# A change to a kernel

A Trainium2 kernel in raw Bass. Each change is traced through the code before it is run; then its result is given, and at the end why.

## The inputs

The reference program's inputs, by name, type and shape:

~~~text
x: float32 [1, 1024, 128]
ctx_1024: float32 [1, 6404, 128]
itok_BxS_0_255: int32 [1, 1024]
L0_attn_key_in: float32 [8, 256, 128]
L0_attn_value: float32 [8, 256, 128]
L0_attn_qkv_w: float32 [384, 128]
L0_attn_qkv_b: float32 [384]
L0_attn_off_w: float32 [32, 128]
L0_attn_lin2_w: float32 [1, 32]
L0_attn_lin2_b: float32 [1]
L0_xattn_Wqkv: float32 [4, 384, 128]
L0_xattn_bqkv: float32 [4, 384]
L0_xattn_Wo: float32 [4, 128, 128]
L0_xattn_bo: float32 [4, 128]
L0_xattn_Wq_c: float32 [4, 128, 128]
L0_xattn_Wkv_c: float32 [4, 256, 128]
L0_xattn_Wo_c: float32 [4, 128, 128]
L0_xattn_Wg: float32 [4, 512, 128]
L0_xattn_Wu: float32 [4, 512, 128]
L0_xattn_Wd: float32 [4, 128, 512]
L0_xattn_n1: float32 [4, 128]
L0_xattn_n2: float32 [4, 128]
L0_xattn_n3: float32 [4, 128]
L0_xattn_nf: float32 [128]
L0_ffn_Wr: float32 [128, 8]
L0_ffn_br: float32 [8]
L0_ffn_W1: float32 [8, 128, 512]
L0_ffn_b1: float32 [8, 512]
L0_ffn_W2: float32 [8, 512, 128]
L0_ffn_b2: float32 [8, 128]
~~~

## The kernel

This version passes the check below. Parts that the changes do not touch are left out, as marked.

~~~python
from contextlib import ExitStack
import numpy as np
import concourse.bass as bass
from concourse import mybir
ALU = mybir.AluOpType
ACT = mybir.ActivationFunctionType
F32 = mybir.dt.float32
BF16 = mybir.dt.bfloat16
I32 = mybir.dt.int32
AX_X = mybir.AxisListType.X
P = 128
T = 1024
D = 128
NT = T // P
CH = 512
NCH = T // CH
TPC = CH // P
WINDOWS = (4, 16, 64, 32)
WH = len(WINDOWS)
WD = D // WH
LAYERS = 4
LN_EXP = "natural_log_exp_and_others"
H = 16
HD = D // H
QUADS = H // 4
# ... lines 26 to 31 left out
FT = F // P
# ... lines 33 to 35 left out
E = 8
# ... lines 37 to 39 left out
MT = MF // P
# ... lines 41 to 46 left out
C_ID, C_MEAN, C_MASKT, C_MASKQ, C_NEGI, C_HM, C_REL = 0, 128, 256, 384, 512, 640, 644
# ... lines 48 to 52 left out
WA_QK, WA_V, WA_BV, WA_SM = 0, 4 * D, 5 * D, 6 * D
# ... lines 54 to 59 left out
WW_Q, WW_K, WW_V, WW_BV, WW_OFF, WW_SM = 0, D, 2 * D, 3 * D, 4 * D, 4 * D + WD
WW_COLS = 4 * D + WD + 4
# ... lines 62 to 64 left out
def attention_steps():
    maxima = []
    for u, (g, c) in enumerate(UNITS):
        mine = []
        for t in range(TPC * c, TPC * (c + 1)):
# ... lines 70 to 72 left out
            width = P * (t % TPC + 1)
# ... lines 74 to 84 left out
    for u, (g, c) in enumerate(UNITS):
        blocks = TPC * (c + 1)
# ... lines 87 to 98 left out
    while maxima or products or outs:
# ... lines 100 to 106 left out
        if products:
# ... lines 108 to 111 left out
            else:
                diag = 0.7 if q[3] >= TPC * UNITS[q[2]][1] else 0.0
# ... lines 114 to 149 left out
def build(nc, x_t, seg_row, seg_col, consts, tables, win_w, mem_t, layer_a, layer_b, router, w1, w2,
# ... lines 151 to 154 left out
    with ctx:
        ps = ctx.enter_context(nc.psum_tensor("ps", [P, 8, CH], F32))
# ... lines 157 to 160 left out
        mask_q = sb("mask_q", [P, P], BF16)
        neg_i = sb("neg_i", [P, P], BF16)
        ident, mean_w = con[:, C_ID:C_ID + P], con[:, C_MEAN:C_MEAN + P]
        head_mask = con[:, C_HM:C_HM + WH]
        rel = con[:, C_REL:C_REL + T]
# ... lines 166 to 187 left out
        max_q = sb("max_q", [P, 2, 4, TPC])
        max_f = sb("max_f", [P, 2, 4, TPC])
        max_s = sb("max_s", [4 * TPC, P])
        max_p = sb("max_p", [4 * TPC, 2, 3, P], BF16)
# ... lines 192 to 197 left out
        def sem(name):
            if name not in names:
                names[name] = pool[len(names)]
            return names[name]
# ... lines 202 to 213 left out
        def chain(eng, name):
            s, n = sem(name), [0]
            def link(ins):
                n[0] += 1
                ins.then_inc(s, 1)
                eng.wait_ge(s, n[0])
            return link
        def chunk(c):
            return slice(c * CH, (c + 1) * CH)
        def tile(t):
            return slice(t * P, (t + 1) * P)
        def norm(tag, src, dst, layer, eps, weight=None, made=None, order=range(NCH)):
            centred, squared, mean_ps, var_ps = (
                sem(tag + x) for x in ("_centred", "_squared", "_mean_ps", "_var_ps"))
            logged, root, ready = (sem(tag + x) for x in ("_logged", "_root", "_ready"))
            x = cen if layer else src
            def on_pe(pe):
                if layer:
                    for i, c in enumerate(order):
# ... lines 233 to 236 left out
                for i, c in enumerate(order):
# ... lines 238 to 240 left out
            def on_act(act):
                for i, c in enumerate(order):
# ... lines 243 to 247 left out
                for i, c in enumerate(order):
                    act.wait_ge(var_ps, i + 1)
                    nc.scalar.activation(rs[:, chunk(c)], ps[:, 6 + c, :], ACT.Ln,
                                         bias=eps).then_inc(logged, 1)
                    act.wait_ge(logged, i + 1)
                    nc.scalar.activation(rs[:, chunk(c)], rs[:, chunk(c)], ACT.Exp,
                                         scale=-0.5).then_inc(root, 1)
            def on_dve(dve):
                if layer:
                    for i, c in enumerate(order):
# ... lines 258 to 261 left out
                for i, c in enumerate(order):
                    dve.wait_ge(root, i + 1)
                    if weight is None:
                        nc.vector.tensor_tensor(dst[:, chunk(c)], x[:, chunk(c)], rs[:, chunk(c)],
                                                ALU.mult).then_inc(ready, 1)
                    else:
                        nc.vector.scalar_tensor_tensor(dst[:, chunk(c)], x[:, chunk(c)], weight,
                                                       rs[:, chunk(c)], ALU.mult, ALU.mult).then_inc(ready, 1)
            return (on_pe, on_act, on_dve, ready) if dst is not None else (on_pe, on_act, root)
        def load_phase(win):
            with phase() as block:
                got, cast = sem("got"), sem("cast")
                @block.sync
                def _(sp):
                    sp.dma_start(x_res[:, :], x_t).then_inc(got, 16)
                    sp.dma_start(con[:, :], consts).then_inc(got, 16)
                    sp.dma_start(win[:, :], win_w).then_inc(loaded, 16)
# ... lines 279 to 295 left out
                def _(dve):
# ... lines 297 to 299 left out
                    nc.vector.tensor_copy(mask_q[:, :], con[:, C_MASKQ:C_MASKQ + P])
                    nc.vector.tensor_copy(neg_i[:, :], con[:, C_NEGI:C_NEGI + P])
            end_phase()
        def segments(v, link):
            v.wait_ge(loaded, 16 * 10)
            link(nc.vector.tensor_copy(seg_q[:, :], seg_i))
            for t in range(NT):
                nc.vector.tensor_scalar(mask_near[:, t, :], tab[:, R_IOTA:R_IOTA + NEAR],
                                        seg_q[:, t:t + 1], NEG, ALU.is_gt, ALU.mult)
# ... lines 309 to 311 left out
            link(nc.vector.tensor_scalar(flag[:, 2:3], flag[:, 0:1], float(NEAR - 1), None, ALU.is_gt))
# ... lines 313 to 315 left out
        def window_phase(win):
            q_m = [big[:, 2 * T * i:2 * T * (i + 1)].bitcast(F32) for i in range(WH)]
            k_t = big[:, 8 * T:10 * T].bitcast(F32)
            v_n = big[:, 10 * T:12 * T].bitcast(F32).rearrange("p (t d) -> p t d", t=NT)
            relu = big[:, 12 * T:14 * T].bitcast(F32)
            prob_q = [big[:, 14 * T + 2 * T * i:16 * T + 2 * T * i].bitcast(F32) for i in range(3)]
            hide = [big[:, (20 + i) * T:(21 + i) * T] for i in range(3)]
            off = big[0:WD, 24 * T:26 * T].bitcast(F32)
            more = parts[:, :, :, :].rearrange("p a b t -> p (a b t)").bitcast(F32).rearrange("p (g n) -> p g n", n=CH)
            more2 = o_n[:, :, :].rearrange("p a b -> p (a b)").rearrange("p (g n) -> p g n", n=CH)
            prob_t = ([prob[:, i // 2, i % 2, :] for i in range(8)] + [more[:, i, :] for i in range(6)]
                      + [more2[:, i, :] for i in range(2)])
            slots = len(prob_t)
            dx = sb("dx", [P, 1 + WH, NT])
            bq_m = sb("bq_m", [P, WH])
            wmax = sb("wmax", [P, 2, WH * NT])
            wbias = sb("wbias", [P, WH * NT])
            wsum = sb("wsum", [P, WH * NT])
            wrec = sb("wrec", [P, WH * NT])
            scale = 2.0 / float(np.sqrt(T))
            units = [(t, i) for t in range(NT) for i in range(WH)]
            with phase() as block:
# ... lines 338 to 344 stand in the diff
                    w = NT - t
                    for b in range(0, w, 4):
                        groups.append((len(groups), n, b, min(4, w - b)))
                by_unit = {n: [g for g in groups if g[1] == n] for n in range(len(units))}
                @block.tensor
                def _(pe):
# ... lines 351 to 379 stand in the diff
                            bank = ps[:, 2 * (n % 2) + b // CH, 0:nn]
                            nc.tensor.matmul(bank, q_m[i][:, tile(t)], k_t[:, t * P + b:t * P + b + nn],
                                             start=True, stop=False)
                            mm = nc.tensor.matmul(bank, neg_i[:, :], hide[n % 3][:, b:b + nn],
                                                  start=False, stop=True)
                        mm.then_inc(s_ps, 1)
                    def turn(n):
                        pe.wait_ge(p_n, n + 1)
                        for g, _, b, cnt in by_unit[n]:
                            if g >= 2:
                                pe.wait_ge(pt_ok, g - 1)
                            for k in range(cnt):
                                mm = nc.tensor.transpose(ps[:, 4 + g % 2, tile(k)],
                                                         prob_q[n % 3][:, tile(b + k)], ident)
                            mm.then_inc(pt_ps, 1)
                    def values(t):
                        if t >= 2:
                            pe.wait_ge(o_ok, t - 1)
                        mine = [by_unit[WH * t + i] for i in range(WH)]
                        pe.wait_ge(pt_ok, mine[-1][-1][0] + 1)
                        for b in range(NT - t):
                            for i in range(WH):
                                g = mine[i][b // 4][0]
                                mm = nc.tensor.matmul(ps[i * WD:(i + 1) * WD, 6 + t % 2, 0:P],
                                                      v_n[:, t + b, i * WD:(i + 1) * WD],
                                                      prob_t[g % slots][:, tile(b % 4)],
# ... lines 406 to 412 stand in the diff
                    for n in range(len(units) + 1):
                        if n + 2 < len(units):
                            scores(n + 2)
                        if n < len(units):
                            turn(n)
                        if n >= WH and n % WH == 0:
                            values(n // WH - 1)
# ... lines 420 to 444 stand in the diff
                    act.wait_ge(z_ps, 1)
                    nc.scalar.activation(dx[:, 0, :], ps[:, 6, 0:NT], ACT.Sigmoid,
                                         bias=win[:, WW_SM + 3:WW_SM + 4]).then_inc(z_ps, 1)
                    nc.scalar.preload_act_table_set(LN_EXP)
                    def exps(n):
                        t, i = units[n]
                        w = T - t * P
                        act.wait_ge(m_ok, n + 1)
                        if n >= 3:
                            act.wait_ge(pt_ps, by_unit[n - 3][-1][0] + 1)
                        if w > CH:
                            src = ps[:, 2 * (n % 2):2 * (n % 2) + 2, :].rearrange("p a b -> p (a b)")[:, 0:w]
                        else:
                            src = ps[:, 2 * (n % 2), 0:w]
                        nc.scalar.activation(prob_q[n % 3][:, 0:w], src, ACT.Exp, bias=wbias[:, n:n + 1],
                                             scale=scale, accum_out=wsum[:, n:n + 1]).then_inc(p_ok, 1)
                    def take(n):
                        for g, _, b, cnt in by_unit[n]:
                            act.wait_ge(pt_ps, g + 1)
                            if g >= slots:
                                act.wait_ge(o_ps, groups[g - slots][1] // WH + 1)
                            nc.scalar.copy(prob_t[g % slots][:, 0:cnt * P], ps[:, 4 + g % 2, 0:cnt * P]
                                           ).then_inc(pt_ok, 1)
                    for n in range(len(units) + 1):
                        if n < len(units):
                            exps(n)
                        if n >= 1:
                            take(n - 1)
                @block.vector
                def _(dve):
                    link = chain(dve, "dve_step")
                    norm_dve(dve)
# ... lines 477 to 496 stand in the diff
                        dve.wait_ge(s_ps, n + 1)
                        if w > CH:
                            src = ps[:, 2 * (n % 2):2 * (n % 2) + 2, :].rearrange("p a b -> p (a b)")[:, 0:w]
                        else:
                            src = ps[:, 2 * (n % 2), 0:w]
                        link(nc.vector.tensor_reduce(wmax[:, 0, n:n + 1], src, AX_X, ALU.max))
                        nc.vector.tensor_scalar(wbias[:, n:n + 1], wmax[:, 0, n:n + 1], -scale, None,
                                                ALU.mult).then_inc(m_ok, 1)
                    def normalise(n):
                        t, i = units[n]
                        w = T - t * P
                        dve.wait_ge(p_ok, n + 1)
                        link(nc.vector.reciprocal(wrec[:, n:n + 1], wsum[:, n:n + 1]))
                        nc.vector.tensor_scalar(prob_q[n % 3][:, 0:w], prob_q[n % 3][:, 0:w], wrec[:, n:n + 1],
                                                None, ALU.mult).then_inc(p_n, 1)
                    def add_out(t):
                        dve.wait_ge(o_ps, t + 1)
                        nc.vector.tensor_tensor(x_res[:, tile(t)], x_res[:, tile(t)], ps[:, 6 + t % 2, 0:P],
                                                ALU.add).then_inc(o_ok, 1)
# ... lines 516 to 521 stand in the diff
                            add_out((n - 6) // WH)
                    add_out(NT - 1)
            end_phase()
        def self_attention_phase(layer):
            steps = attention_steps()
            scale = HD ** -0.5
            heads = [slice(4 * g, 4 * g + 4) for g in range(QUADS)]
            closed = [s[1] for s in steps if s[0] == "value" and s[4]]
            out_n = {s[2]: s[1] for s in steps if s[0] == "outT"}
            diagonal = [s[1] for s in steps if s[0] == "value" and s[3] >= TPC * UNITS[s[2]][1]]
            with phase() as block:
                wb_ok, proj, roped, took = sem("wb_ok"), sem("proj"), sem("roped"), sem("took")
                part1, part2, part3 = sem("part1"), sem("part2"), sem("part3")
                rest = sem("rest")
                spread = [sem(f"spread{c}") for c in range(NCH)]
                v_ps, v_ok = sem("v_ps"), sem("v_ok")
                ring_in, ring_out = sem("ring_in"), sem("ring_out")
                max_ok = sem("max_ok")
                max_split = sem("max_split")
                max_rows = [sem(f"max_rows{u % 2}") for u in range(len(UNITS))]
                score_in, prob_ok, value_ok = sem("score_in"), sem("prob_ok"), sem("value_ok")
                ot_ok = sem("ot_ok")
                causal_ok = sem("causal_ok")
                turned, taken, made = sem("turned"), sem("taken"), sem("made")
# ... lines 546 to 549 left out
                def _(sp):
                    sp.dma_start(wb[:, :], layer_b[bass.ds(layer, 1), :, :].rearrange("a p n -> (a p) n")
                                 ).then_inc(wb_ok, 16)
                    for c in range(NCH):
                        for want, ready in enumerate((part1, part2, part3)):
# ... lines 555 to 560 left out
                    for u, (g, c) in enumerate(UNITS):
# ... lines 562 to 567 left out
                def _(pe):
                    norm_pe(pe)
                    for c in range(NCH):
                        pe.wait_ge(h_ok, c + 1)
                        for i in range(4):
                            nc.tensor.matmul(ps[:, 4 * c + i, :], wa[:, WA_QK + i * D:WA_QK + (i + 1) * D],
                                             h[:, chunk(c)], start=True, stop=True).then_inc(proj, 1)
                    for c in range(NCH):
                        pe.wait_ge(took, 4)
                        for t in range(TPC):
                            mm = nc.tensor.matmul(ps[:, c, tile(t)], h[:, tile(TPC * c + t)],
# ... lines 579 to 582 left out
                    def turn_output(c):
                        pe.wait_ge(prob_ok, 2 * closed[-1] + 2)
                        pe.wait_ge(ring_out, max(n for u, n in out_n.items() if UNITS[u][1] == c) + 1)
                        for t in range(TPC):
                            mm = nc.tensor.transpose(ps[:, turn_bank[c], tile(t)], o_n[:, TPC * c + t, :],
# ... lines 588 to 590 left out
                    for s in steps:
# ... lines 592 to 597 left out
                        if s[0] == "max":
                            t, parts_, full = s[3:]
                            if c not in ready:
                                pe.wait_ge(spread[c], 16 * 2 * SLOTS)
                                ready.add(c)
                            for j, k0, width, col in parts_:
                                mm = nc.tensor.matmul(ps[:, bank, col:col + width],
                                                      q_x[0:MAX_ROW, c, 4 * g + j, tile(t % TPC)],
# ... lines 606 to 608 left out
                                if not full:
                                    mm = nc.tensor.matmul(ps[:, bank, col + width - P:col + width], id_b[:, :],
                                                          mask_q[:, :], start=False, stop=True)
                            mm.then_inc(ring_in, 1)
                        elif s[0] == "maxT":
                            pe.wait_ge(max_ok, u + 1)
                            nc.tensor.transpose(ps[0:4 * TPC, bank, 0:P],
                                                max_q[:, u % 2, :, :].rearrange("p j t -> p (j t)"), ident
                                                ).then_inc(ring_in, 1)
                        elif s[0] == "outT":
# ... lines 619 to 621 left out
                            for t in range(TPC):
                                mm = nc.tensor.transpose(ps[:, bank, tile(t)], o_t[:, tile(t)], ident)
                            mm.then_inc(ring_in, 1)
                        elif s[0] == "score":
# ... lines 626 to 633 left out
                            for i in range(2):
                                j = 4 * g + 2 * pair + i
                                bank = ps[:, 3 + 2 * (m % 2) + i, 0:width]
                                mm = nc.tensor.matmul(bank, k_x[0:KROWS, kb // TPC, j, tile(kb % TPC)],
# ... lines 638 to 640 left out
                        else:
# ... lines 642 to 644 left out
                            if kb >= TPC * c:
# ... lines 646 to 658 left out
                    for i, c in enumerate((1, 0)):
# ... lines 660 to 665 left out
                def _(act):
# ... lines 667 to 677 left out
                    for s in steps:
                        if s[0] == "score":
# ... lines 680 to 686 left out
                            nc.scalar.activation(prob[:, 2 * (item % 2) + pair, :, 0:width],
                                                 ps[:, b:b + 2, 0:width], ACT.Exp, scale=scale
# ... lines 689 to 695 left out
                    for i, c in enumerate((1, 0)):
# ... lines 697 to 699 left out
                def _(pool_):
# ... lines 701 to 706 left out
                    for s in steps:
                        if s[0] == "score" and s[4] >= TPC * UNITS[s[3]][1]:
# ... lines 709 to 714 left out
                def _(dve):
                    link = chain(dve, "dve_step")
                    norm_dve(dve)
                    def rope(n):
                        c, i = n // 2, n % 2
                        dve.wait_ge(proj, 4 * c + 2 * i + 2)
                        b = wa[:, WA_SM + SM_BQ + 2 * i:WA_SM + SM_BQ + 2 * i + 1]
                        br = wa[:, WA_SM + SM_BQ + 2 * i + 1:WA_SM + SM_BQ + 2 * i + 2]
                        nc.vector.scalar_tensor_tensor(tmp[:, 0, :], ps[:, 4 * c + 2 * i, :], b,
                                                       cos_t[:, chunk(c)], ALU.add, ALU.mult
                                                       ).then_inc(took, 1)
                        nc.vector.scalar_tensor_tensor(tmp[:, 1, :], ps[:, 4 * c + 2 * i + 1, :], br,
                                                       sin_t[:, chunk(c)], ALU.add, ALU.mult
                                                       ).then_inc(took, 1)
                        dve.wait_ge(took, 2 * n + 2)
                        nc.vector.tensor_tensor(qk[:, i, chunk(c)], tmp[:, 0, :], tmp[:, 1, :],
                                                ALU.add).then_inc(roped, 1)
# ... lines 732 to 742 left out
                    bv = wa[:, WA_BV:WA_BV + D].rearrange("p (h d) -> p h d", h=H).unsqueeze(1).broadcast_to([P, TPC, H, HD])
                    for c in range(NCH):
                        dve.wait_ge(v_ps, c + 1)
                        nc.vector.tensor_tensor(v_aug[:, TPC * c:TPC * (c + 1), :, 0:HD],
                                                ps[:, c, :].rearrange("p (t h d) -> p t h d", t=TPC, h=H), bv,
                                                ALU.add).then_inc(v_ok, 1)
                    for s in steps:
# ... lines 750 to 754 left out
                        if s[0] == "max":
# ... lines 756 to 759 left out
                            nc.vector.tensor_reduce(dst[:, u % 2, j0:j0 + len(parts_), t % TPC], src, AX_X,
                                                    ALU.max).then_inc(ring_out, 1)
                            if t % TPC == TPC - 1 and not full and j0 + len(parts_) == 4:
# ... lines 763 to 766 left out
                        elif s[0] == "maxT":
                            if u >= 2:
                                dve.wait_ge(max_rows[u - 2], 48 * (u // 2))
                            src = ps[0:4 * TPC, bank, 0:P]
                            part = [max_p[:, u % 2, k, :] for k in range(3)]
                            link(nc.vector.tensor_scalar(part[0], src, -1.0, None, ALU.mult))
                            nc.vector.scalar_tensor_tensor(max_s[:, :], src, -1.0, part[0],
                                                           ALU.mult, ALU.subtract).then_inc(ring_out, 1)
# ... lines 775 to 778 left out
                        elif s[0] == "outT":
                            src = ps[:, bank, :].rearrange("p (t j d) -> p t j d", t=TPC, j=4)
                            link(nc.vector.reciprocal(den[:, :, :], src[:, :, :, HD]))
                            dst = o_n[:, TPC * c:TPC * (c + 1), 4 * g * HD:4 * (g + 1) * HD].rearrange(
                                "p t (j d) -> p t j d", j=4)
                            nc.vector.tensor_tensor(dst, src[:, :, :, 0:HD],
                                                    den[:, :, :].unsqueeze(3).broadcast_to([P, TPC, 4, HD]),
                                                    ALU.mult).then_inc(ring_out, 1)
                            dve.wait_ge(ring_out, n + 1)
                    dve.wait_ge(wb_ok, 16)
                    for col, n, weight in ((WB_QC, D, SM_N2), (WB_G, 2 * F, SM_N3)):
                        nc.vector.tensor_scalar(wb[:, col:col + n], wb[:, col:col + n],
                                                wb[:, WB_SM + weight:WB_SM + weight + 1], None, ALU.mult)
                    for i, c in enumerate((1, 0)):
                        dve.wait_ge(made, i + 1)
                        nc.vector.scalar_tensor_tensor(x_dec[:, chunk(c)], ps[:, made_bank[c], :],
                                                       wb[:, WB_SM + SM_BO:WB_SM + SM_BO + 1],
                                                       x_dec[:, chunk(c)], ALU.add, ALU.add)
            end_phase()
        def linear_phase(src_n, weight, bias):
            with phase() as block:
                turned, taken, made = sem("turned"), sem("taken"), sem("made")
                @block.tensor
                def _(pe):
                    for c in range(NCH):
                        for t in range(TPC):
                            mm = nc.tensor.transpose(ps[:, c, tile(t)], src_n[:, TPC * c + t, :], ident)
# ... lines 806 to 816 left out
                def _(dve):
                    for c in range(NCH):
                        dve.wait_ge(made, c + 1)
                        if bias is None:
                            nc.vector.tensor_tensor(x_dec[:, chunk(c)], x_dec[:, chunk(c)], ps[:, 2 + c, :], ALU.add)
                        else:
                            nc.vector.scalar_tensor_tensor(x_dec[:, chunk(c)], ps[:, 2 + c, :], bias,
                                                           x_dec[:, chunk(c)], ALU.add, ALU.add)
# ... lines 825 to 832 left out
        def near_phase():
# ... lines 834 to 837 left out
            with phase() as block:
                q_ps, q_ok, kv_ps = sem("q_ps"), sem("q_ok"), sem("kv_ps")
                k_ok, v_ok, d_ok = sem("k_ok"), sem("v_ok"), sem("d_ok")
                sums_q = [den[:, :, :].rearrange("p a b -> p (a b)"), max_f[:, 0, :, :].rearrange("p a b -> p (a b)")]
                s_ps, s_out, e_ok, n_ok = sem("s_ps"), sem("s_out"), sem("e_ok"), sem("n_ok")
                t_ps, t_ok, o_ps = sem("t_ps"), sem("t_ok"), sem("o_ps")
                norm_pe, norm_act, rs_ok = norm("norm", x_dec, None, False, eps6)
                @block.tensor
                def _(pe):
# ... lines 847 to 857 left out
                    def scores(t):
# ... lines 859 to 862 left out
                        nc.tensor.matmul(ps[:, t % 2, :].rearrange("p (h k) -> p h k", h=H), id_b[:, :],
                                         mask_near[:, t, :].unsqueeze(1).broadcast_to([P, H, NEAR]),
                                         start=False, stop=True).then_inc(s_ps, 1)
# ... lines 866 to 872 left out
                    def values(t):
                        pe.wait_ge(t_ok, t + 1)
                        for g in range(QUADS):
                            mm = nc.tensor.matmul(ps[:, 4 + t // TPC, tile(t % TPC)], v_bd[:, g, :],
# ... lines 877 to 892 left out
                def _(act):
                    norm_act(act)
                    def exps(t):
                        act.wait_ge(s_out, t + 1)
                        nc.scalar.activation(e_q[t % 3], e_q[t % 3], ACT.Exp, scale=cross_scale).then_inc(e_ok, 1)
# ... lines 898 to 907 left out
                    for c in range(NCH):
                        act.wait_ge(o_ps, TPC * (c + 1))
                        nc.scalar.copy(o_d[:, chunk(c)], ps[:, 4 + c, :]).then_inc(t_ok, 1)
                @block.gpsimd
                def _(pool_):
                    for t in range(NT):
                        pool_.wait_ge(d_ok, t + 1)
                        e3 = e_q[t % 3].rearrange("p (h k) -> p h k", h=H)
                        nc.gpsimd.tensor_tensor(e3, e3, sums_q[t % 2].unsqueeze(2).broadcast_to([P, H, NEAR]),
                                                ALU.mult).then_inc(n_ok, 1)
                @block.vector
                def _(dve):
# ... lines 920 to 922 left out
                    nc.vector.tensor_tensor(k_bd[:, 0:H * NEAR].rearrange("p (h k) -> p h k", h=H),
                                            k_sb.unsqueeze(1).broadcast_to([P, H, NEAR]),
                                            tab[:, R_HM16:R_HM16 + H].unsqueeze(2).broadcast_to([P, H, NEAR]),
                                            ALU.mult).then_inc(k_ok, 1)
                    nc.vector.tensor_tensor(v_bd, ps[:, 3, 0:D].unsqueeze(1).broadcast_to([P, QUADS, D]),
                                            tab[:, R_VMASK:R_VMASK + QUADS * D].rearrange("p (g n) -> p g n", g=QUADS),
                                            ALU.mult).then_inc(v_ok, 1)
                    for c in range(NCH):
                        dve.wait_ge(q_ps, c + 1)
                        dve.wait_ge(rs_ok, c + 1)
                        nc.vector.tensor_tensor(qc[:, chunk(c)], ps[:, c, :], rs[:, chunk(c)], ALU.mult
                                                ).then_inc(q_ok, 1)
                    def shift(t):
                        dve.wait_ge(s_ps, t + 1)
# ... lines 937 to 941 left out
                        nc.vector.tensor_tensor(e_q[t % 3].rearrange("p (h k) -> p h k", h=H), s3,
                                                m.unsqueeze(2).broadcast_to([P, H, NEAR]),
                                                ALU.subtract).then_inc(s_out, 1)
                    def sums(t):
# ... lines 946 to 949 left out
                        link(nc.vector.tensor_reduce(sums_q[t % 2], e3, AX_X, ALU.add))
# ... lines 951 to 956 left out
                    for c in range(NCH):
                        dve.wait_ge(o_ps, NT + c + 1)
                        nc.vector.tensor_tensor(x_dec[:, chunk(c)], x_dec[:, chunk(c)], ps[:, 6 + c, :], ALU.add)
            end_phase()
        def feed_forward_phase(layer):
# ... lines 962 to 964 left out
            units = [(c, f) for c in range(NCH) for f in range(FT)]
            with phase() as block:
                wa_ok, up, scaled, silu, hid_ok, down = (
                    sem(x) for x in ("wa_ok", "up", "scaled", "silu", "hid_ok", "down"))
# ... lines 969 to 975 left out
                def _(pe):
                    norm_pe(pe)
                    def ups(n):
                        c, f = units[n]
# ... lines 980 to 986 left out
                    def downs(n):
                        c, f = units[n]
# ... lines 989 to 993 left out
                    for n in range(len(units) + 2):
# ... lines 995 to 1006 left out
                def _(dve):
                    def scale(n):
# ... lines 1009 to 1012 left out
                        for i, dst in enumerate((gate[n % 3], up_n[n % 3])):
                            dve.wait_ge(up, 2 * n + 1 + i)
                            nc.vector.tensor_tensor(dst, ps[:, 2 * (n % 3) + i, :], rs[:, chunk(c)],
                                                    ALU.mult).then_inc(scaled, 1)
                    for n in range(len(units) + 1):
                        if n < len(units):
                            scale(n)
                        if n:
# ... lines 1021 to 1023 left out
                            nc.vector.tensor_tensor(hid[:, f, chunk(c)], gate[(n - 1) % 3], up_n[(n - 1) % 3],
                                                    ALU.mult).then_inc(hid_ok, 1)
# ... lines 1026 to 1029 left out
        def far_path():
# ... lines 1031 to 1035 left out
            hide = h[:, 0:P]
# ... lines 1037 to 1044 left out
            def start():
                with phase() as block:
                    q_ps = sem("q_ps")
# ... lines 1048 to 1074 left out
            def block_phase(kb, sums):
                units = [(t, g) for t in range(NT) for g in range(QUADS)]
                with phase() as block:
                    mem_ok, kv_ps, kv_ok, hide_ok = (sem(x) for x in ("mem_ok", "kv_ps", "kv_ok", "hide_ok"))
                    s_ps, s_out, e_ok, t_ps, t_ok, o_ps, o_out = (
                        sem(x) for x in ("s_ps", "s_out", "e_ok", "t_ps", "t_ok", "o_ps", "o_out"))
# ... lines 1081 to 1085 left out
                    def _(pe):
# ... lines 1087 to 1092 left out
                        for n, (t, g) in enumerate(units):
                            pe.wait_ge(hide_ok, t + 1)
# ... lines 1095 to 1098 left out
                            nc.tensor.matmul(ps[:, 2, :].rearrange("p (j k) -> p j k", j=4), id_b[:, :],
                                             hide_b.unsqueeze(1).broadcast_to([P, 4, KEYS]), start=False,
                                             stop=True).then_inc(s_ps, 1)
# ... lines 1102 to 1112 left out
                            for j in range(4):
                                col = (4 * g + j) * HD
# ... lines 1115 to 1118 left out
                    def _(act):
                        if sums:
                            for n in range(len(units)):
                                act.wait_ge(s_out, n + 1)
                                nc.scalar.activation(e_far, e_far, ACT.Exp, scale=cross_scale).then_inc(e_ok, 1)
# ... lines 1124 to 1128 left out
                    def _(dve):
# ... lines 1130 to 1140 left out
                        for n, (t, g) in enumerate(units):
                            if g == 0:
# ... lines 1143 to 1146 left out
                                if n:
                                    dve.wait_ge(s_ps, n)
                                nc.vector.tensor_scalar(hide_b, hide, NEG, None, ALU.mult).then_inc(hide_ok, 1)
                            dve.wait_ge(s_ps, n + 1)
# ... lines 1151 to 1166 left out
                            if g == QUADS - 1:
                                dve.wait_ge(o_ps, n + 1)
                                nc.vector.tensor_tensor(o_n[:, t, :], o_n[:, t, :], ps[:, 4, 0:D],
                                                        ALU.add).then_inc(o_out, 1)
# ... lines 1171 to 1195 left out
        units = [(c, e, f) for c in range(NCH) for e in range(E) for f in range(MT)]
        EARLY = 16
        early_h = big[:, 16 * T:32 * T].bitcast(F32).rearrange("p (n t) -> p n t", n=EARLY)
        def route_phase():
            small = cen[:, 0:14 * NT * E].rearrange("p (n t e) -> p n t e", n=14, t=NT)
            prob_e, best, cand, one1, one2, rest, chosen, gates_s, gates_f, r1 = (small[:, i] for i in range(10))
            col = lambda i: small[:, 10, i, :]
# ... lines 1203 to 1215 left out
            with phase() as block:
                l_ps, l_ok, e_ok = sem("l_ps"), sem("l_ok"), sem("e_ok")
                added, up, silu = sem("added"), sem("up"), sem("silu")
                norm_pe, norm_act, norm_dve, n_ok = norm("norm", x_dec, h, False, eps6, nf_col[:, 0:1])
                ln_pe, ln_act, ln_dve, h_ok = norm("ln", x_res, h, True, eps5, None, added)
                got = sem("got")
                parts_ok, t_ps, t_ok, r_ps, r_out = (sem(x) for x in ("parts_ok", "t_ps", "t_ok", "r_ps", "r_out"))
                g_ok, gt_ps = sem("g_ok"), sem("gt_ps")
# ... lines 1224 to 1276 left out
                def _(act):
# ... lines 1278 to 1281 left out
                    for n in range(EARLY):
                        c, e, f = units[n]
                        act.wait_ge(up, n + 1)
                        col = RT_B1 + e * MT + f
                        nc.scalar.activation(early_h[:, n, :], ps[:, 4 + n % 4, :], ACT.Silu,
                                             bias=rt[:, col:col + 1]).then_inc(silu, 1)
                @block.vector
                def _(dve):
# ... lines 1290 to 1292 left out
                    for c in range(NCH):
                        dve.wait_ge(n_ok, c + 1)
                        nc.vector.tensor_tensor(x_res[:, chunk(c)], x_res[:, chunk(c)], h[:, chunk(c)],
                                                ALU.add).then_inc(added, 1)
# ... lines 1297 to 1372 left out
        def experts_phase():
            act_h = [early_h[:, n, :] if n < EARLY else prob[:, n % 3, 0, :] for n in range(len(units))]
            gated = [prob[:, i, 1, :] for i in range(3)]
            with phase() as block:
                up, gate_ps, gate_used, silu, hid_ok, down, done, stored = (
                    sem(x) for x in ("up", "gate_ps", "gate_used", "silu", "hid_ok", "down", "done", "stored"))
# ... lines 1379 to 1416 left out
                def _(act):
                    for n in range(EARLY, len(units)):
# ... lines 1419 to 1422 left out
                        col = RT_B1 + e * MT + f
# ... lines 1424 to 1426 left out
                def _(dve):
                    for n, (c, e, f) in enumerate(units):
# ... lines 1429 to 1433 left out
                        nc.vector.tensor_tensor(gated[n % 3], act_h[n], ps[:, 3 + (n // MT) % 2, :],
                                                ALU.mult).then_inc(hid_ok, 1)
                        if e == E - 1 and f == MT - 1:
                            dve.wait_ge(down, n + 1)
                            nc.vector.tensor_tensor(x_res[:, chunk(c)], x_res[:, chunk(c)], ps[:, 6 + c, :],
                                                    ALU.add).then_inc(done, 1)
            end_phase()
        def decoder_input_phase():
            with phase() as block:
                filled = sem("filled")
# ... lines 1444 to 1461 left out
        win = wb[:, 0:WW_COLS]
# ... lines 1463 to 1512 left out
def layout(v):
    a = {k: np.asarray(x) for k, x in v.items()}
    con, tab = constants()
    col = lambda x: np.asarray(x).reshape(-1, 1)
    wide = lambda x: np.broadcast_to(np.asarray(x).reshape(1, -1), (P, np.size(x)))
    win = np.zeros((P, WW_COLS), np.float32)
# ... lines 1519 to 1568 left out
~~~

## The check

Each version is built for the chip and then run in the instruction-level simulator with its race detector on. The run must end, and the outputs must be finite and agree with the reference within bounds. A version can fail by a data race, a semaphore race, a deadlock, NaN or inf, wrong values, a read of memory that it has not written, or a refusal by the build. The simulator fills memory that was never written with NaN and refuses most reads of bytes that still belong to an earlier tile. The race detector takes semaphore waits and drains, with what follows from them, as order. Queue order serves between TensorE's matmuls and transposes, except in the row-tile case below; on another engine it does not order a compute instruction's write after an earlier compute instruction's read, whatever the distance. It also counts as data races, when nothing orders them, two engines on one PSUM bank and 32-partition quadrant, reads included; two matmuls from different row tiles of one tiling mode into one bank and quadrant; and two Pool instructions in which different Q7 cores both read or both write the same 16 partitions, the cores being counted from each operand's start partition. A wait on an engine's compute instruction covers its earlier compute instructions. Most reads of SBUF or PSUM bytes last written under another tensor's name are refused, padding included.

## Change 1, to the kernel above

~~~diff
--- before.py
+++ after.py
@@ -338,7 +338,8 @@
                 proj, proj_out = sem("proj"), sem("proj_out")
                 relu_ok, off_ps, off_ok, z_ps, dx_ok = (sem(x) for x in ("relu_ok", "off_ps", "off_ok", "z_ps", "dx_ok"))
                 norm_pe, norm_act, norm_dve, h_ok = norm("norm", x_res, h, True, eps5)
-                hide_ok, s_ps, p_ok, p_n = sem("hide_ok"), sem("s_ps"), sem("p_ok"), sem("p_n")
+                hide_ok = [sem("hide_even"), sem("hide_odd")]
+                s_ps, p_ok, p_n = sem("s_ps"), sem("p_ok"), sem("p_n")
                 m_ok, pt_ps, pt_ok, o_ps, o_ok = (sem(x) for x in ("m_ok", "pt_ps", "pt_ok", "o_ps", "o_ok"))
                 groups = []
                 for n, (t, i) in enumerate(units):
@@ -351,29 +352,35 @@
                     norm_pe(pe)
                     pe.wait_ge(h_ok, NCH)
                     pe.wait_ge(loaded, 16 * 10)
-                    for j, col in enumerate((WW_K, WW_Q)):
+                    def project(j, col):
                         for c in range(NCH):
                             nc.tensor.matmul(ps[:, 2 * j + c, :], win[:, col:col + D], h[:, chunk(c)],
                                              start=True, stop=True).then_inc(proj, 1)
-                    for c in range(NCH):
-                        for t in range(TPC):
-                            mm = nc.tensor.matmul(ps[:, 4 + c, tile(t)], h[:, tile(TPC * c + t)],
-                                                  win[:, WW_V:WW_V + D], start=True, stop=True)
-                        mm.then_inc(proj, 1)
+                    project(0, WW_K)
                     for c in range(NCH):
                         pe.wait_ge(relu_ok, c + 1)
                         nc.tensor.matmul(ps[0:WD, 6 + c, :], win[:, WW_OFF:WW_OFF + WD], relu[:, chunk(c)],
                                          start=True, stop=True).then_inc(off_ps, 1)
+                    project(1, WW_Q)
                     pe.wait_ge(off_ok, NCH)
                     for t in range(NT):
                         mm = nc.tensor.matmul(ps[:, 6, t:t + 1], off[:, tile(t)],
                                               win[0:WD, WW_SM + 2:WW_SM + 3], start=True, stop=True)
                     mm.then_inc(z_ps, 1)
+                    for c in range(NCH):
+                        for t in range(TPC):
+                            mm = nc.tensor.matmul(ps[:, 4 + c, tile(t)], h[:, tile(TPC * c + t)],
+                                                  win[:, WW_V:WW_V + D], start=True, stop=True)
+                        mm.then_inc(proj, 1)
                     def scores(n):
                         t, i = units[n]
+                        if t == 0:
+                            pe.wait_ge(proj_out, (2, 3, 6, 7)[i])
+                        if n == 1:
+                            pe.wait_ge(proj_out, 7)
                         if n >= 2:
                             pe.wait_ge(p_ok, n - 1)
-                        pe.wait_ge(hide_ok, n + 1)
+                        pe.wait_ge(hide_ok[n % 2], n // 2 + 1)
                         w = T - t * P
                         for b in range(0, w, CH):
                             nn = min(CH, w - b)
@@ -406,7 +413,6 @@
                                                       start=(b == 0), stop=(b == NT - t - 1),
                                                       tile_position=(0, i * WD))
                         mm.then_inc(o_ps, 1)
-                    pe.wait_ge(proj_out, 7)
                     pe.wait_ge(dx_ok, 1)
                     scores(0)
                     scores(1)
@@ -420,25 +426,19 @@
                 @block.gpsimd
                 def _(pool_):
                     pool_.wait_ge(dx_ok, 1)
-                    for n, (t, i) in enumerate(units):
+                    for n in range(1, len(units), 2):
+                        t, i = units[n]
                         w = T - t * P
                         if n >= 3:
                             pool_.wait_ge(s_ps, n - 2)
                         nc.gpsimd.tensor_scalar(hide[n % 3][:, 0:w], rel[:, 0:w], dx[:, 1 + i, t:t + 1], None,
-                                                ALU.is_gt).then_inc(hide_ok, 1)
+                                                ALU.is_gt).then_inc(hide_ok[1], 1)
                 @block.scalar
                 def _(act):
                     norm_act(act)
                     for c in range(NCH):
                         act.wait_ge(h_ok, c + 1)
                         nc.scalar.activation(relu[:, chunk(c)], h[:, chunk(c)], ACT.Relu).then_inc(relu_ok, 1)
-                    act.wait_ge(proj, 4)
-                    act.wait_ge(proj_out, 1)
-                    for i in range(WH):
-                        for c in range(NCH):
-                            ins = nc.scalar.activation(q_m[i][:, chunk(c)], ps[:, 2 + c, :], ACT.Identity,
-                                                       bias=bq_m[:, i:i + 1], scale=head_mask[:, i:i + 1])
-                        ins.then_inc(proj_out, 1)
                     act.wait_ge(off_ps, NCH)
                     for c in range(NCH):
                         ins = nc.scalar.copy(off[:, chunk(c)], ps[0:WD, 6 + c, :]).then_inc(off_ok, 1)
@@ -477,20 +477,36 @@
                     segments(dve, link)
                     link(nc.vector.tensor_scalar(bq_m[:, :], head_mask, win[:, WW_SM:WW_SM + 1], None, ALU.mult))
                     dve.wait_ge(proj, 2)
-                    link(nc.vector.tensor_scalar(k_t[:, :], ps[:, 0:2, :].rearrange("p a b -> p (a b)"),
-                                                 win[:, WW_SM + 1:WW_SM + 2], None, ALU.add))
-                    nc.vector.tensor_copy(bq_m[:, :], bq_m[:, :]).then_inc(proj_out, 1)
-                    dve.wait_ge(proj, 6)
-                    bv = win[:, WW_BV:WW_BV + D].unsqueeze(1).broadcast_to([P, TPC, D])
-                    for c in range(NCH):
-                        nc.vector.tensor_tensor(v_n[:, TPC * c:TPC * (c + 1), :],
-                                                ps[:, 4 + c, :].rearrange("p (t d) -> p t d", t=TPC), bv,
-                                                ALU.add).then_inc(proj_out, 1)
+                    nc.vector.tensor_scalar(k_t[:, :], ps[:, 0:2, :].rearrange("p a b -> p (a b)"),
+                                            win[:, WW_SM + 1:WW_SM + 2], None, ALU.add).then_inc(proj_out, 1)
+                    def mask_q(i):
+                        nc.vector.tensor_scalar(q_m[i][:, :], ps[:, 2:4, :].rearrange("p a b -> p (a b)"),
+                                                head_mask[:, i:i + 1], bq_m[:, i:i + 1], ALU.mult, ALU.add
+                                                ).then_inc(proj_out, 1)
+                    dve.wait_ge(proj, 4)
+                    mask_q(0)
                     dve.wait_ge(z_ps, 2)
                     for i in range(WH):
                         link(nc.vector.tensor_scalar(dx[:, 1 + i, :], dx[:, 0, :], float(T), float(WINDOWS[i]),
                                                      ALU.mult, ALU.add))
                     nc.vector.tensor_copy(dx[:, 0, :], dx[:, 1, :]).then_inc(dx_ok, 1)
+                    def hide_keys(n):
+                        t, i = units[n]
+                        w = T - t * P
+                        if n >= 3:
+                            dve.wait_ge(s_ps, n - 2)
+                        nc.vector.tensor_scalar(hide[n % 3][:, 0:w], rel[:, 0:w], dx[:, 1 + i, t:t + 1], None,
+                                                ALU.is_gt).then_inc(hide_ok[0], 1)
+                    hide_keys(0)
+                    mask_q(1)
+                    dve.wait_ge(proj, 6)
+                    bv = win[:, WW_BV:WW_BV + D].unsqueeze(1).broadcast_to([P, TPC, D])
+                    for c in range(NCH):
+                        nc.vector.tensor_tensor(v_n[:, TPC * c:TPC * (c + 1), :],
+                                                ps[:, 4 + c, :].rearrange("p (t d) -> p t d", t=TPC), bv,
+                                                ALU.add).then_inc(proj_out, 1)
+                    mask_q(2)
+                    mask_q(3)
                     def maxima(n):
                         t, i = units[n]
                         w = T - t * P
@@ -516,6 +532,8 @@
                     for n in range(len(units) + 1):
                         if n < len(units):
                             maxima(n)
+                        if n % 2 == 0 and n + 2 < len(units):
+                            hide_keys(n + 2)
                         if n >= 1:
                             normalise(n - 1)
                         if n >= 6 and (n - 6) % WH == 0:
~~~

### Trace

1. Hunks in order.
   - Semaphores: `hide_ok` becomes a list of two, `hide_even` and `hide_odd`.
   - TensorE: K projection (banks 0, 1), then the offset matmuls (6, 7), Q projection (2, 3), z (bank 6), V (4, 5). `scores` gains waits on `proj_out` and waits on `hide_ok[n % 2]`.
   - TensorE: the single `pe.wait_ge(proj_out, 7)` goes.
   - Pool: makes only odd `hide` tiles.
   - ScalarE: the `q_m` activations and their two waits go.
   - VectorE: `k_t` increments `proj_out` itself; `mask_q(i)` writes `q_m`; `hide_keys` makes even tiles; the V add moves.
   - VectorE loop: `hide_keys(n + 2)` after `maxima(n)` for even n.

2. `proj` counts. K gives 1, 2; Q gives 3, 4; V gives 5, 6. VectorE reads banks 0, 1 after `dve.wait_ge(proj, 2)`, banks 2, 3 after `proj, 4`, banks 4, 5 after `proj, 6`. Each threshold matches the new issue order, and TensorE matmuls complete in program order by the Trainium skill's TensorE page. Only TensorE increments it.

3. `proj_out` counts. All increments are now on VectorE: `k_t` 1, `mask_q(0)` 2, `mask_q(1)` 3, v_n for c=0 4, c=1 5, `mask_q(2)` 6, `mask_q(3)` 7. The waits are `(2, 3, 6, 7)[i]`: unit 0 at 2 has `k_t` and `q_m[0]`; unit 1 at 3 has `q_m[1]`; unit 2 at 6 has `q_m[2]`; unit 3 at 7 has `q_m[3]`. Units with t ≥ 1 come after unit 3 on the same queue. With a single incrementing engine no other increment can meet these waits.

4. Does `scores(1)` overwrite the Q projection while VectorE still reads it? `scores(1)` writes banks `2 * (1 % 2) + b // CH`, that is 2 and 3, and the last `mask_q` reads them. The line `if n == 1: pe.wait_ge(proj_out, 7)` covers all four reads. `scores(0)` writes banks 0, 1, whose only reader so far is `k_t`; `proj_out` 2 covers it. While `mask_q(1..3)` read banks 2, 3, TensorE writes 0, 1: different banks, no collision.

5. Other banks. `turn(0)` writes banks 4 and 5 and comes after `scores(1)`, hence after 7, hence after both v_n reads of banks 4, 5. z writes bank 6 after `pe.wait_ge(off_ok, NCH)`, that is after both ScalarE copies out of 6 and 7. The sigmoid reads bank 6 while TensorE writes V into 4, 5. `values(0)` writes bank 6 after `dx_ok`, which follows `z_ps` 2, incremented by the sigmoid. Q projection into 2, 3 runs beside ScalarE's reads of 6, 7. No pair shares a bank. The z matmuls have K = 32; V goes to other banks, and bank 6 is next written behind those semaphores.

6. Can the reordered start deadlock? TensorE: K, then `relu_ok` 1 and 2. ScalarE increments it after `h_ok` alone, its wait on `proj` being gone. Then the offset matmuls, Q, `off_ok` 2 (ScalarE needs `off_ps` 2, already issued), z, V, `dx_ok`. VectorE: proj 2, proj 4, `z_ps` 2, dx, `hide_keys(0)` without a wait because n < 3, `mask_q(1)`, proj 6, v_n, `mask_q(2)`, `mask_q(3)`. V is issued before TensorE waits on `dx_ok`, and nothing up to there needs a score. This closes without a cycle.

7. `hide_ok` counts. VectorE increments the even one for n = 0, 2, …, 30, Pool the odd one for n = 1, 3, …, 31; 16 each. The wait is `n // 2 + 1`: n=0 and 1 want 1, n=14 wants 8, n=30 and 31 want 16. In the loop n=28 issues `hide_keys(30)`; n=30 fails `n + 2 < 32`. Counts agree.

8. Three `hide` slots, two writers. n=4 on VectorE writes `hide[1]`, last written by Pool for n=1 and read by `scores(1)`. `dve.wait_ge(s_ps, n - 2)` is s_ps 2, incremented by that score's last matmul, which waited for Pool's `hide_ok[1]` ≥ 1. So both the write and the read are ordered before. Pool n=3 writes `hide[0]` after s_ps 1, the same argument with VectorE n=0. A middle case, n=17: slot 2, previous n=14 by VectorE, s_ps 15 covers `scores(14)`. The last, n=31: slot 1, previous n=28, s_ps 29. n=2 is the first use of slot 2. Ordered throughout.

9. Does the steady loop lock? TensorE at loop n wants tile n+2. For even n, VectorE makes it after `maxima(n)`, which needs s_ps n+1, already issued by TensorE. `hide_keys(n+2)` itself needs s_ps n, weaker. VectorE gets there after `normalise(n-2)` (p_ok n-1) and any earlier add_out: loop n=6 has `add_out(0)`, needing `values(0)`, which TensorE issues in its loop 4. At loop n=8, tile 10 comes after loop 6's add_out, and TensorE's loop 8 is past loop 4. `scores(2)` needs p_ok 1, which ScalarE gives after `maxima(0)`. For odd n Pool runs alone, waiting only on s_ps. No cycle.

10. Operands and same-engine hazards. `mask_q(i)` reads one PSUM tensor over two banks, as the `k_t` instruction also does, with two `[P, 1]` scalars, `head_mask` and `bq_m`. ScalarE accepted them before as scale and bias, and mult then add is the same formula. `bq_m` is written under `link`, which waits, so VectorE's read is not stale; the Trainium skill warns that such scalars are read stale without a wait. `dx[:, 1 + i, :]` is also under `link` before `hide_keys(0)` reads it. Dropping `link` on `k_t` is safe, since only TensorE reads `k_t`, behind `proj_out`. Pool reads dx after `dx_ok`.

11. Does the local `mask_q` hide the SBUF tensor `mask_q`? The def is local to this phase's VectorE function; the tensor is used in `load_phase` and the attention phase, in other scopes. `segments` takes its own names. No misuse in the printed lines.

12. Buffers: `q_m` occupies `big[0:8T]`, `k_t` 8T to 10T, `relu` 12T to 14T, `hide` 20T to 23T, `off` from 24T; the writers overlap nothing. One extra semaphore is used; the pool's length is in omitted lines, but attention names clearly more semaphores than this phase's roughly two dozen. Removing the Identity activations leaves ScalarE's `z_ps` wait and preload as they were.

13. No fault is found. The riskiest new access is `scores(1)` writing banks 2 and 3 over the Q projection that VectorE reads four times; `pe.wait_ge(proj_out, 7)` under `n == 1` closes it. The shared `hide` slots are closed by `s_ps`. The forecast is a pass.

Verdict before the run: it passes the check (chance of passing: 93 in 100).

### Result

The version passed the check.

## Why change 1 passed

A near version failed with a data race:

~~~text
PsumBankConflict: PSUM bank conflict (core 0): Activation READ(ps) and the earlier DVE READ(ps) both use PSUM bank 2, partitions 0-31, and nothing orders them: the earlier instruction is DVE instruction #27 and engine Activation is only synchronized with DVE instructions through #26.
[cut]
~~~

From that version to this one (the hunks that bear on the fault; 4 others are left out):

~~~diff
--- before.py
+++ after.py
@@ -375,4 +375,8 @@
                     def scores(n):
                         t, i = units[n]
+                        if t == 0:
+                            pe.wait_ge(proj_out, (2, 3, 6, 7)[i])
+                        if n == 1:
+                            pe.wait_ge(proj_out, 7)
                         if n >= 2:
                             pe.wait_ge(p_ok, n - 1)
@@ -445,11 +447,4 @@
                                          bias=win[:, WW_SM + 3:WW_SM + 4]).then_inc(z_ps, 1)
                     nc.scalar.preload_act_table_set(LN_EXP)
-                    act.wait_ge(proj, 4)
-                    act.wait_ge(proj_out, 1)
-                    for i in range(2):
-                        for c in range(NCH):
-                            ins = nc.scalar.activation(q_m[i][:, chunk(c)], ps[:, 2 + c, :], ACT.Identity,
-                                                       bias=bq_m[:, i:i + 1], scale=head_mask[:, i:i + 1])
-                        ins.then_inc(q_act, 1)
                     def exps(n):
                         t, i = units[n]
@@ -490,5 +485,5 @@
                                                 ).then_inc(proj_out, 1)
                     dve.wait_ge(proj, 4)
-                    mask_q(2)
+                    mask_q(0)
                     dve.wait_ge(z_ps, 2)
                     for i in range(WH):
~~~

The easiest place to break is PSUM banks 2 and 3, where `project(1, WW_Q)` leaves Q. All four `mask_q(i)` read them on VectorE, and the change deletes the ScalarE loop that read `ps[:, 2 + c, :]`. Only one engine is left reading Q. TensorE is the next to touch the banks, in `scores(1)`, held by `if n == 1:` `pe.wait_ge(proj_out, 7)`, the increment of `mask_q(3)`.

The near version split the reading: ScalarE made `q_m[0]` and `q_m[1]`, and VectorE ran `mask_q(2)` right after `dve.wait_ge(proj, 4)`. ScalarE waited for `proj` 4 and `proj_out` 1, and the latter, if the near version keeps this one's order there, comes from `k_t`, before `mask_q(2)`. The message fits: Activation is synchronized with DVE only through #26, and the conflicting DVE read of bank 2 is #27. Likely #26 is the `k_t` instruction, #27 is `mask_q(2)`, and the Activation read is the Identity activation; the message names the engines, `ps` and bank 2, not the source lines.

The deciding rule is in the check's text and the Trainium skill's PSUM page: two engines on one bank and quadrant conflict, reads included. The page measured ScalarE-read with VectorE-read as an error on trn2. The kernel before the change also read banks 2 and 3 on ScalarE, but there VectorE's printed reads of the projections took banks 0, 1, 4 and 5.

The trace in hindsight. Steps 3 and 4 decided it: `proj_out` counts to 7 on VectorE alone, and `scores(1)` waits for 7 before it overwrites Q. The two-reader danger that the near run exposed is met by step 1's note that ScalarE's `q_m` activations go; step 5's "No pair shares a bank" is about the other banks, and the trace did not name a ScalarE read beside a VectorE read of Q.

No step's conclusion is found false, but step 6 gives a wrong reason in "its wait on `proj` being gone": the removed waits stood after the `relu` loop, so they never held back `relu_ok`, only the later ScalarE work such as the `off` copies. Recounted: 16 `hide_ok` increments each way, `proj` to 6, slot 2 for n=17 after n=14, slot 1 for n=31 after n=28.

Step 12 rested in part on the unprinted length of the semaphore pool; that the build accepted the version settles it. The run also settles the deadlock question of steps 6 and 9 for the simulator.

To carry over. When PSUM reads move between ScalarE and VectorE, check that no bank and quadrant is left with readers on both engines that only a shared producer's semaphore orders, and that the next TensorE write waits for the last reader.
